# A change to a kernel

A Trainium2 kernel in Tile for eight cores. Each change is traced through the code before it is run; then its result is given, and at the end why.

## The inputs

From the reference program:

~~~python
kernel_name = 'mk_seq_postln_d1_jaxref_r8_15bff9'
_drawn_inputs = setup_float32
def setup_float32(seed: int=0):
    np.random.seed(seed)
    _w = jnp.asarray
    def _L0_attn_setup():
        import jax, jax.numpy as jnp
        import numpy as np
        B, S, E, H = (2, 256, 128, 16)
        D = E // H
        key = jax.random.key(0)
        k1, k2, k3 = jax.random.split(key, 3)
        x = jax.random.normal(k1, (B, S, E), dtype=jnp.float32)
        lim_qkv = np.sqrt(6.0 / (E + 3 * E)).astype(np.float32)
        lim_out = np.sqrt(6.0 / (E + E)).astype(np.float32)
        w_qkv = jax.random.uniform(k2, (E, 3 * E), jnp.float32, -lim_qkv, lim_qkv)
        w_out = jax.random.uniform(k3, (E, E), jnp.float32, -lim_out, lim_out)
        return {'x': x, 'w_qkv': w_qkv, 'w_out': w_out}
    _L0_attn_in = _L0_attn_setup()
    def _L0_ffn_setup():
        import jax, jax.numpy as jnp
        import numpy as np
        B, S = (4, 256)
        D_MODEL, D_FF, N_EXPERTS, TOP_K = (128, 512, 8, 2)
        T = B * S
        CAPACITY_FACTOR, MIN_CAP = (1.25, 4)
        CAP = max(int(CAPACITY_FACTOR * (T * TOP_K / N_EXPERTS)), MIN_CAP)
        key = jax.random.key(0)
        ks = jax.random.split(key, 6)
        def w(k, shape, fan):
            return jax.random.normal(k, shape, jnp.float32) * fan ** (-0.5)
        return {'x': jax.random.normal(ks[0], (B, S, D_MODEL), jnp.float32), 'Wr': w(ks[1], (D_MODEL, N_EXPERTS), D_MODEL), 'W1': w(ks[2], (N_EXPERTS, D_MODEL, D_FF), D_MODEL), 'b1': jnp.zeros((N_EXPERTS, D_FF), jnp.float32), 'W2': w(ks[3], (N_EXPERTS, D_FF, D_MODEL), D_FF), 'b2': jnp.zeros((N_EXPERTS, D_MODEL), jnp.float32), 'fw1': w(ks[4], (D_MODEL, D_FF), D_MODEL), 'fb1': jnp.zeros((D_FF,), jnp.float32), 'fw2': w(ks[5], (D_FF, D_MODEL), D_FF), 'fb2': jnp.zeros((D_MODEL,), jnp.float32)}
    _L0_ffn_in = _L0_ffn_setup()
    _d = {'L0_attn_x': _L0_attn_in['x'], 'L0_attn_w_qkv': _L0_attn_in['w_qkv'], 'L0_attn_w_out': _L0_attn_in['w_out'], 'L0_ffn_Wr': _L0_ffn_in['Wr'], 'L0_ffn_W1': _L0_ffn_in['W1'], 'L0_ffn_b1': _L0_ffn_in['b1'], 'L0_ffn_W2': _L0_ffn_in['W2'], 'L0_ffn_b2': _L0_ffn_in['b2'], 'L0_ffn_fw1': _L0_ffn_in['fw1'], 'L0_ffn_fb1': _L0_ffn_in['fb1'], 'L0_ffn_fw2': _L0_ffn_in['fw2'], 'L0_ffn_fb2': _L0_ffn_in['fb2']}
    _x0 = _d['L0_attn_x']
    _d['L0_attn_x'] = jax.random.normal(jax.random.fold_in(jax.random.key(0), 1), (16, 512, 128), dtype=_x0.dtype)
    del _x0
    return _d
def setup_float32(seed=0):
    import zlib
    import numpy as np
    out = dict(_drawn_inputs(seed))
    spreads = {'L0_ffn_b1': (0.0, 0.46),
     'L0_ffn_b2': (0.0, 0.316),
     'L0_ffn_fb1': (0.0, 0.1),
     'L0_ffn_fb2': (0.0, 0.1)}
    factors = {}
    for name, (base, spread) in spreads.items():
        noise = np.random.default_rng([zlib.crc32(name.encode()), seed]).standard_normal(out[name].shape)
        drawn = base * np.exp(spread * noise) if base else spread * noise
        out[name] = jnp.asarray(drawn.astype(out[name].dtype))
    for name, factor in factors.items():
        out[name] = (out[name] * factor).astype(out[name].dtype)
    return out
def setup_inputs():
    return {k: jnp.asarray(v).astype(jnp.bfloat16) for k, v in setup_float32(0).items()}
~~~

## The kernel

This version passes the check below.

~~~python
import numpy as np
import ml_dtypes
from concourse import bass, mybir
from concourse.libnrt import (
    TRN2_NUM_CORES_PER_NODE,
    PhysicalAddress,
    get_dma_mask_from_physical,
    logical_to_physical_core_id,
)
F32 = mybir.dt.float32
BF = mybir.dt.bfloat16
I32 = mybir.dt.int32
ACTF = mybir.ActivationFunctionType
OP = mybir.AluOpType
AX = mybir.AxisListType
POOL = mybir.EngineType.Pool
H, D, E, S, F = 16, 8, 128, 512, 512
GROUPS = [list(range(8))]
def input_shard_spec():
    return {}
CAP = 320
NS = 324
BIG = 16384.0
CBW, CFW = 768 + NS + 128, 20
PW = 545
SAFE = 64.0
BURST = 8
FORCE_OFF = False
SCALE = float(1.0 / np.sqrt(np.float32(8.0)))
def _consts():
    ident = np.eye(128)
    onesw = np.zeros((128, 4, 32))
    for i in range(4):
        onesw[:, i, 8 * i : 8 * i + 8] = 1.0
    kk, mm = np.meshgrid(np.arange(128), np.arange(128), indexing="ij")
    after = (kk > mm).astype(float)
    before = (kk < mm).astype(float)
    iota = np.broadcast_to(np.arange(NS) - 160.0, (128, NS))
    cb = np.concatenate(
        [ident, onesw.reshape(128, 128), after, before, BIG * ident, np.ones((128, 128)), iota, (kk // 8 == mm // 8)], axis=1
    ).astype(ml_dtypes.bfloat16)
    p = np.arange(128)
    cf = np.zeros((128, 20), np.float32)
    for i in range(4):
        cf[:, i] = ((p % 32) // 8 == i)
    cf[:, 4:12] = np.arange(8)
    cf[:, 12:20] = 384.0 * np.arange(8) - BIG - 1.0
    return cb, cf
def slow_path(nc, tc, ins, out, cb_d, cf_d):
    x_d = ins["L0_attn_x"]
    with tc.sbuf_pool(name="s_c", bufs=1) as cp, tc.sbuf_pool(name="s_w", bufs=2) as wk, tc.psum_pool(
        name="s_p", bufs=1
    ) as pm, tc.psum_pool(name="s_q", bufs=2) as pq:
        def const(shape, dtype, name, src):
            t = cp.tile(shape, dtype, name="s_" + name)
            nc.sync.dma_start(out=t[:], in_=src)
            return t
        cb = const([128, CBW], BF, "cb", cb_d[:, :])
        cf = const([128, CFW], F32, "cf", cf_d[:, :])
        wqkv = const([128, 384], BF, "wqkv", ins["L0_attn_w_qkv"][:, :])
        wo = const([128, 128], BF, "wo", ins["L0_attn_w_out"][:, :])
        wr = const([128, 8], BF, "wr", ins["L0_ffn_Wr"][:, :])
        w1 = cp.tile([128, 9, 512], BF, name="s_w1")
        w2 = cp.tile([128, 9, 4, 128], BF, name="s_w2")
        b1 = cp.tile([128, 9, 4], BF, name="s_b1")
        b2 = cp.tile([1, 9, 128], BF, name="s_b2")
        for e in range(9):
            a, b_, c_, d_ = (
                (ins["L0_ffn_W1"][e, :, :], ins["L0_ffn_b1"][e, :], ins["L0_ffn_W2"][e, :, :], ins["L0_ffn_b2"][e, :])
                if e < 8
                else (ins["L0_ffn_fw1"][:, :], ins["L0_ffn_fb1"][:], ins["L0_ffn_fw2"][:, :], ins["L0_ffn_fb2"][:])
            )
            nc.sync.dma_start(out=w1[:, e, :], in_=a)
            nc.sync.dma_start(out=b1[:, e, :], in_=b_.rearrange("(c p) -> p c", p=128))
            nc.sync.dma_start(out=w2[:, e, :, :], in_=c_.rearrange("(c p) d -> p c d", p=128))
            nc.sync.dma_start(out=b2[:, e, :], in_=d_.rearrange("(o d) -> o d", o=1))
        b1f = cp.tile([128, 9, 4], F32, name="s_b1f")
        nc.vector.tensor_copy(b1f[:], b1[:])
        ident, before, ones, bigid = cb[:, 0:128], cb[:, 384:512], cb[:, 640:768], cb[:, 512:640]
        ones_row = cb[0:1, 640:768]
        cs = cp.tile([128, 8], F32, name="s_cs")
        csp = pm.tile([128, 8], F32, tag="s_small", name="s_csp")
        nc.tensor.matmul(csp[:], ones, wr[:], start=True, stop=True)
        nc.vector.tensor_copy(cs[:], csp[:])
        wop = pm.tile([128, 128], BF, tag="s_tr", name="s_wop")
        nc.tensor.transpose(wop[:], wo[:], ident)
        woT = cp.tile([128, 128], BF, name="s_woT")
        nc.vector.tensor_copy(woT[:], wop[:])
        wwp = pm.tile([128, 8], F32, tag="s_small", name="s_wwp")
        nc.tensor.matmul(wwp[:], woT[:], wr[:], start=True, stop=True)
        wowr = cp.tile([128, 8], BF, name="s_wowr")
        nc.vector.tensor_copy(wowr[:], wwp[:])
        carry = cp.tile([128, 8], F32, name="s_carry")
        nc.vector.memset(carry[:], 0.0)
        xT = cp.tile([128, 512], BF, name="s_xT")
        kT = cp.tile([128, 512], BF, name="s_kT")
        V = cp.tile([128, 4, 128], BF, name="s_V")
        def norm(z, o):
            st = wk.tile([128, 6], F32, tag="s_st", name="s_st")
            mv = wk.tile([128, 2], F32, tag="s_mv", name="s_mv")
            rs = wk.tile([128, 1], F32, tag="s_rs", name="s_rs")
            nc.vector.bn_stats(st[:], z)
            nc.vector.bn_aggr(mv[:], st[:])
            nc.vector.tensor_scalar(rs[:], mv[:, 1:2], 1e-5, None, op0=OP.add)
            nc.scalar.activation(rs[:], rs[:], ACTF.Sqrt)
            nc.vector.reciprocal(rs[:], rs[:])
            nc.vector.tensor_scalar(o, z, mv[:, 0:1], rs[:], op0=OP.subtract, op1=OP.mult)
            return mv, rs
        with tc.For_i(0, 16, 1) as b:
            xb = wk.tile([128, 4, 128], BF, tag="s_xb", name="s_xb")
            nc.sync.dma_start(out=xb[:], in_=x_d[bass.ds(b, 1), :, :].rearrange("o (c p) e -> p (o c) e", p=128))
            tp = pq.tile([128, 4, 128], BF, tag="s_t4", name="s_xtp")
            for c in range(4):
                nc.tensor.transpose(tp[:, c, :], xb[:, c, :], ident)
            nc.vector.tensor_copy(xT[:], tp[:].rearrange("p c d -> p (c d)"))
            kp = pq.tile([128, 512], F32, tag="s_big", name="s_kp")
            nc.tensor.matmul(kp[:], wqkv[:, 128:256], xT[:], start=True, stop=True)
            nc.vector.tensor_copy(kT[:], kp[:])
            vp = pq.tile([128, 4, 128], F32, tag="s_big", name="s_vp")
            for c in range(4):
                nc.tensor.matmul(vp[:, c, :], xT[:, c * 128 : (c + 1) * 128], wqkv[:, 256:384], start=True, stop=True)
            nc.vector.tensor_copy(V[:], vp[:])
            with tc.For_i(0, 4, 1) as q:
                rows = bass.ds(q * 128, 128)
                xq = wk.tile([128, 128], BF, tag="s_xq", name="s_xq")
                nc.sync.dma_start(out=xq[:], in_=x_d[bass.ds(b, 1), rows, :].rearrange("o p e -> p (o e)"))
                tr = pm.tile([128, 128], BF, tag="s_tr", name="s_xqp")
                nc.tensor.transpose(tr[:], xq[:], ident)
                xqT = wk.tile([128, 128], BF, tag="s_xqT", name="s_xqT")
                nc.vector.tensor_copy(xqT[:], tr[:])
                qp = pm.tile([128, 128], F32, tag="s_acc", name="s_qp")
                nc.tensor.matmul(qp[:], wqkv[:, 0:128], xqT[:], start=True, stop=True)
                qm = wk.tile([128, 4, 128], BF, tag="s_qm", name="s_qm")
                for i in range(4):
                    nc.vector.tensor_scalar(qm[:, i, :], qp[:], cf[:, i : i + 1], None, op0=OP.mult)
                on = wk.tile([128, 128], BF, tag="s_on", name="s_on")
                for h in range(16):
                    g, i = h // 4, h % 4
                    sc = pq.tile([128, 512], F32, tag="s_big", name="s_sc")
                    nc.tensor.matmul(
                        sc[:], qm[32 * g : 32 * g + 32, i, :], kT[32 * g : 32 * g + 32, :], start=True, stop=True
                    )
                    mx = wk.tile([128, 1], F32, tag="s_mx", name="s_mx")
                    nc.vector.tensor_reduce(mx[:], sc[:], axis=AX.X, op=OP.max)
                    nc.vector.tensor_scalar(mx[:], mx[:], -SCALE, None, op0=OP.mult)
                    p = wk.tile([128, 4, 128], BF, tag="s_pr", name="s_pr")
                    sm = wk.tile([128, 1], F32, tag="s_sm", name="s_sm")
                    nc.scalar.activation(
                        p[:].rearrange("p c t -> p (c t)"), sc[:], ACTF.Exp, bias=mx[:], scale=SCALE, accum_out=sm[:]
                    )
                    nc.vector.reciprocal(sm[:], sm[:])
                    tp2 = pq.tile([128, 4, 128], BF, tag="s_t4", name="s_ptp")
                    for c in range(4):
                        nc.tensor.transpose(tp2[:, c, :], p[:, c, :], ident)
                    pT = wk.tile([128, 4, 128], BF, tag="s_pT", name="s_pT")
                    nc.vector.tensor_copy(pT[:], tp2[:])
                    av = pm.tile([128, 8], F32, tag="s_small", name="s_av")
                    for c in range(4):
                        nc.tensor.matmul(av[:], pT[:, c, :], V[:, c, 8 * h : 8 * h + 8], start=c == 0, stop=c == 3)
                    nc.vector.tensor_scalar(on[:, 8 * h : 8 * h + 8], av[:], sm[:], None, op0=OP.mult)
                tr2 = pm.tile([128, 128], BF, tag="s_tr", name="s_onp")
                nc.tensor.transpose(tr2[:], on[:], ident)
                onT = wk.tile([128, 128], BF, tag="s_onT", name="s_onT")
                nc.vector.tensor_copy(onT[:], tr2[:])
                z = pm.tile([128, 128], F32, tag="s_acc", name="s_z")
                nc.tensor.matmul(z[:], xqT[:], ident, start=True, stop=False)
                nc.tensor.matmul(z[:], onT[:], wo[:], start=False, stop=True)
                x1 = wk.tile([128, 128], BF, tag="s_x1", name="s_x1")
                mv, rs = norm(z[:], x1[:])
                lg = pm.tile([128, 8], F32, tag="s_small", name="s_lg")
                nc.tensor.matmul(lg[:], xqT[:], wr[:], start=True, stop=False)
                nc.tensor.matmul(lg[:], onT[:], wowr[:], start=False, stop=True)
                L = wk.tile([128, 8], F32, tag="s_L", name="s_L")
                t8 = wk.tile([128, 8], F32, tag="s_t8", name="s_t8")
                nc.vector.tensor_scalar(t8[:], cs[:], mv[:, 0:1], None, op0=OP.mult)
                nc.vector.tensor_tensor(L[:], lg[:], t8[:], op=OP.subtract)
                nc.vector.tensor_scalar(L[:], L[:], rs[:], None, op0=OP.mult)
                m8 = wk.tile([128, 8], F32, tag="s_m8", name="s_m8")
                i8 = wk.tile([128, 8], mybir.dt.uint32, tag="s_i8", name="s_i8")
                i8f = wk.tile([128, 8], F32, tag="s_i8f", name="s_i8f")
                nc.vector.max(m8[:], L[:])
                nc.vector.max_index(i8[:], m8[:], L[:])
                nc.vector.tensor_copy(i8f[:], i8[:])
                ex = wk.tile([128, 8], F32, tag="s_ex", name="s_ex")
                nc.vector.tensor_scalar(t8[:], m8[:], m8[:, 0:1], None, op0=OP.subtract)
                Z = wk.tile([128, 2], F32, tag="s_Z", name="s_Z")
                nc.scalar.activation(ex[:], t8[:], ACTF.Exp, accum_out=Z[:, 0:1])
                nc.vector.tensor_tensor(Z[:, 1:2], ex[:, 0:1], ex[:, 1:2], op=OP.add)
                nc.vector.tensor_scalar(Z[:, 0:1], Z[:, 0:1], 1e-9, None, op0=OP.mult)
                nc.vector.tensor_tensor(Z[:, 0:1], Z[:, 0:1], Z[:, 1:2], op=OP.max)
                nc.vector.reciprocal(Z[:, 0:1], Z[:, 0:1])
                nc.vector.tensor_scalar(ex[:], ex[:], Z[:, 0:1], None, op0=OP.mult)
                oh = wk.tile([128, 2, 8], F32, tag="s_oh", name="s_oh")
                W = wk.tile([128, 9], F32, tag="s_W", name="s_W")
                for u in range(2):
                    nc.vector.tensor_scalar(oh[:, u, :], cf[:, 4:12], i8f[:, u : u + 1], None, op0=OP.is_equal)
                A = wk.tile([128, 8], BF, tag="s_A", name="s_A")
                nc.vector.tensor_tensor(A[:], oh[:, 0, :], oh[:, 1, :], op=OP.add)
                nc.vector.tensor_scalar(W[:, 0:8], oh[:, 0, :], ex[:, 0:1], None, op0=OP.mult)
                nc.vector.scalar_tensor_tensor(W[:, 0:8], oh[:, 1, :], ex[:, 1:2], W[:, 0:8], op0=OP.mult, op1=OP.add)
                nfb = wk.tile([128, 1], F32, tag="s_nfb", name="s_nfb")
                nc.vector.memset(nfb[:], 1.0)
                for e in range(8):
                    E_ = wk.tile([128, 1], BF, tag="s_E", name="s_E")
                    nc.vector.tensor_tensor(E_[:], A[:, e : e + 1], nfb[:], op=OP.mult)
                    rk = pm.tile([128, 2], F32, tag="s_small", name="s_rk")
                    nc.tensor.matmul(rk[:, 0:1], bigid, E_[:], start=True, stop=False)
                    nc.tensor.matmul(rk[:, 0:1], before, E_[:], start=False, stop=False)
                    nc.tensor.matmul(rk[:, 0:1], ident, E_[:], start=False, stop=True)
                    nc.tensor.matmul(rk[:, 1:2], ones, E_[:], start=True, stop=True)
                    le = wk.tile([128, 1], F32, tag="s_le", name="s_le")
                    nc.vector.tensor_scalar(
                        le[:], rk[:, 0:1], carry[:, e : e + 1], BIG + CAP, op0=OP.add, op1=OP.is_le
                    )
                    nc.vector.tensor_tensor(nfb[:], nfb[:], le[:], op=OP.mult)
                    nc.vector.tensor_tensor(carry[:, e : e + 1], carry[:, e : e + 1], rk[:, 1:2], op=OP.add)
                nc.vector.tensor_scalar(W[:, 0:8], W[:, 0:8], nfb[:], None, op0=OP.mult)
                nc.vector.tensor_scalar(W[:, 8:9], nfb[:], -1.0, 1.0, op0=OP.mult, op1=OP.add)
                tr3 = pm.tile([128, 128], BF, tag="s_tr", name="s_x1p")
                nc.tensor.transpose(tr3[:], x1[:], ident)
                x1T = wk.tile([128, 128], BF, tag="s_x1T", name="s_x1T")
                nc.vector.tensor_copy(x1T[:], tr3[:])
                acc = wk.tile([128, 128], F32, tag="s_accs", name="s_accs")
                nc.vector.tensor_copy(acc[:], x1[:])
                for e in range(9):
                    hp = pq.tile([128, 4, 128], F32, tag="s_big", name="s_hp")
                    hT = wk.tile([128, 4, 128], BF, tag="s_hT", name="s_hT")
                    for f in range(4):
                        nc.tensor.matmul(hp[:, f, :], w1[:, e, f * 128 : (f + 1) * 128], x1T[:], start=True, stop=True)
                        nc.scalar.activation(hT[:, f, :], hp[:, f, :], ACTF.Gelu, bias=b1f[:, e, f : f + 1])
                    yp = pm.tile([128, 128], F32, tag="s_acc", name="s_yp")
                    nc.tensor.matmul(yp[:], ones_row, b2[:, e, :], start=True, stop=False)
                    for f in range(4):
                        nc.tensor.matmul(yp[:], hT[:, f, :], w2[:, e, f, :], start=False, stop=f == 3)
                    nc.vector.scalar_tensor_tensor(
                        acc[:], yp[:], W[:, e : e + 1], acc[:], op0=OP.mult, op1=OP.add
                    )
                o = wk.tile([128, 128], BF, tag="s_o", name="s_o")
                norm(acc[:], o[:])
                nc.sync.dma_start(out=out[bass.ds(b, 1), rows, :].rearrange("o p e -> p (o e)"), in_=o[:])
def kernel(tc, ins, outs):
    nc = tc.nc
    out = outs[0]
    cb_np, cf_np = _consts()
    cb_d = nc.inline_tensor(cb_np, name="cb")
    cf_d = nc.inline_tensor(cf_np, name="cf")
    table = nc.dram_tensor("ytable", (1024, 384), BF)
    with tc.sbuf_pool(name="flag", bufs=1) as fp:
        flag = fp.tile([1, 1], I32, name="flag")
        with tc.manual_schedule(engines={mybir.EngineType.Activation}):
            fast_path(nc, tc, ins, out, cb_d, cf_d, table, flag)
        if not FORCE_OFF:
            go = nc.values_load(flag[:], min_val=0, max_val=1)
            with tc.If(go > 0):
                slow_path(nc, tc, ins, out, cb_d, cf_d)
def bc(ap, axis, n):
    dims = [tuple(d) for d in ap.ap]
    dims.insert(axis, (0, n))
    return bass.AP(ap.tensor, ap.offset, dims)
def to_rank0(arm):
    first = arm.logical - arm.logical % 8
    phys = [logical_to_physical_core_id(first + r, arm.node_id_4, trn_type="TRN2") for r in range(8)]
    return PhysicalAddress.from_phys(phys[0]).pnc, [get_dma_mask_from_physical(s, phys[0]) for s in phys]
def fast_path(nc, tc, ins, out, cb_d, cf_d, table, flag):
    with tc.sbuf_pool(name="const", bufs=1) as cp, tc.sbuf_pool(name="sm", bufs=3) as sm, tc.sbuf_pool(
        name="work", bufs=2
    ) as wk, tc.sbuf_pool(name="pp", bufs=4) as pp, tc.psum_pool(name="sc", bufs=1) as scp, tc.psum_pool(
        name="av", bufs=2
    ) as avp, tc.psum_pool(name="ms", bufs=2) as msp:
        pid = nc.sync.partition_id()
        x_sb = [cp.tile([128, 4, 128], BF, name=f"x{b}") for b in range(2)]
        nc.sync.dma_start(
            out=x_sb[0][:], in_=ins["L0_attn_x"][bass.ds(pid, 1), :, :].rearrange("o (p c) e -> p (o c) e", c=4)
        )
        cb = cp.tile([128, CBW], BF, name="cbt")
        nc.scalar.dma_start(out=cb[:, 0:256], in_=cb_d[:, 0:256])
        wqkv = cp.tile([128, 384], BF, name="wqkv")
        nc.scalar.dma_start(out=wqkv[:], in_=ins["L0_attn_w_qkv"][:, :])
        cf = cp.tile([128, CFW], F32, name="cft")
        nc.scalar.dma_start(out=cf[:], in_=cf_d[:, :])
        def load(shape, name, src):
            t = cp.tile(shape, BF, name=name)
            nc.sync.dma_start(out=t[:], in_=src)
            return t
        nc.sync.dma_start(
            out=x_sb[1][:], in_=ins["L0_attn_x"][bass.ds(pid + 8, 1), :, :].rearrange("o (p c) e -> p (o c) e", c=4)
        )
        nc.sync.dma_start(out=cb[:, 256:CBW], in_=cb_d[:, 256:CBW])
        wo = load([128, 128], "wo", ins["L0_attn_w_out"][:, :])
        wr = load([128, 8], "wr", ins["L0_ffn_Wr"][:, :])
        fw1 = load([128, 512], "fw1", ins["L0_ffn_fw1"][:, :])
        fw2 = load([128, 4, 128], "fw2", ins["L0_ffn_fw2"][:, :].rearrange("(c p) d -> p c d", p=128))
        fb1 = load([128, 4], "fb1", ins["L0_ffn_fb1"][:].rearrange("(c p) -> p c", p=128))
        fb2 = load([1, 128], "fb2", ins["L0_ffn_fb2"][:].rearrange("(o d) -> o d", o=1))
        own = bass.ds(pid, 1)
        W1 = load([128, 512], "W1", ins["L0_ffn_W1"][own, :, :].rearrange("o p f -> p (o f)"))
        W2 = load([128, 4, 128], "W2", ins["L0_ffn_W2"][own, :, :].rearrange("o (c p) d -> p (o c) d", p=128))
        b1 = load([128, 4], "b1", ins["L0_ffn_b1"][own, :].rearrange("o (c p) -> p (o c)", p=128))
        b2 = load([1, 128], "b2", ins["L0_ffn_b2"][own, :])
        pidv = nc.vector.partition_id()
        ident = cb[:, 0:128]
        onesw = cb[:, 128:256].rearrange("p (i c) -> p i c", i=4)
        after, before, bigid = cb[:, 256:384], cb[:, 384:512], cb[:, 512:640]
        ones = cb[:, 640:768]
        ones_row = cb[0:1, 640:768]
        iota = cb[:, 768 : 768 + NS]
        hsum = cb[:, 768 + NS : 896 + NS]
        eidx, ebase = cf[:, 4:12], cf[:, 12:20]
        vw = []
        for b in range(2):
            t = cp.tile([128, 16, 128], BF, name=f"vw{b}")
            nc.gpsimd.memset(t[:], 0.0)
            vw.append(t)
        sc = scp.tile([128, 4, 512], F32, name="sc")
        heads = {}
        def head(b):
            ps = msp.tile([128, 512], BF, tag="ms", name=f"xtp{b}")
            for c in range(4):
                nc.tensor.transpose(ps[:, c * 128 : (c + 1) * 128], x_sb[b][:, c, :], ident)
            xT = cp.tile([128, 512], BF, name=f"xT{b}")
            nc.vector.tensor_copy(xT[:], ps[:])
            psk = msp.tile([128, 512], F32, tag="ms", name=f"kp{b}")
            nc.tensor.matmul(psk[:], wqkv[:, 128:256], xT[:], start=True, stop=True)
            psq = msp.tile([128, 512], F32, tag="ms", name=f"qp{b}")
            nc.tensor.matmul(psq[:], wqkv[:, 0:128], xT[:], start=True, stop=True)
            kT = cp.tile([128, 512], BF, name=f"kT{b}")
            if b == 0:
                nc.scalar.copy(kT[:], psk[:])
            else:
                nc.vector.tensor_copy(kT[:], psk[:])
            qT = cp.tile([128, 512], BF, name=f"qT{b}")
            nc.vector.tensor_copy(qT[:], psq[:])
            qm = cp.tile([128, 4, 512], BF, name=f"qm{b}")
            for i in range(4):
                nc.vector.tensor_scalar(qm[:, i, :], qT[:], cf[:, i : i + 1], None, op0=OP.mult)
            psv = msp.tile([128, 512], F32, tag="ms", name=f"vp{b}")
            for c in range(4):
                nc.tensor.matmul(
                    psv[:, c * 128 : (c + 1) * 128], xT[:, c * 128 : (c + 1) * 128], wqkv[:, 256:384],
                    start=True, stop=True,
                )
            v = vw[b][:]
            va = bass.AP(v.tensor, v.offset, [v.ap[0], (128, 16), (40, 4), (1, 8)])
            nc.vector.tensor_copy(va, psv[:].rearrange("p (a i d) -> p a i d", i=4, d=8))
            ab = sm.tile([128, 2], F32, tag="ab", name="ab")
            nc.vector.tensor_reduce(ab[:, 0:1], qT[:], axis=AX.X, op=OP.max, apply_absolute_value=True)
            nc.vector.tensor_reduce(ab[:, 1:2], kT[:], axis=AX.X, op=OP.max, apply_absolute_value=True)
            nc.vector.tensor_tensor(bnd[:, b : b + 1], ab[:, 0:1], ab[:, 1:2], op=OP.mult)
            heads[b] = (xT, kT, qm)
        bnd = cp.tile([128, 2], F32, name="bnd")
        state = {"n": 0, "pend": None}
        class Unit:
            def __init__(self, b, c0, c1):
                self.b, self.c0, self.c1 = b, c0, c1
                self.n = (c1 - c0) * 128
                self.steps = [
                    (i, t) for i in range(0, 4, 256 // self.n) for t in range(4)
                ]
                self.ab = None
        def scores(u, step):
            xT, kT, qm = heads[u.b]
            i0, t = step
            half = state["n"] % 2
            state["n"] += 1
            dst = sc[:, :, half * 256 : half * 256 + 256]
            for ii in range(256 // u.n):
                for g in range(4):
                    nc.tensor.matmul(
                        dst[:, g, ii * u.n : (ii + 1) * u.n],
                        kT[32 * g : 32 * g + 32, t * 128 : (t + 1) * 128],
                        qm[32 * g : 32 * g + 32, i0 + ii, u.c0 * 128 : u.c1 * 128],
                        start=True, stop=True,
                    )
            p = pp.tile([128, 4, 256], BF, tag="p", name="p")
            nc.scalar.activation(p[:], dst, ACTF.Exp, scale=SCALE)
            return p
        def values(u, step, p):
            i0, t = step
            if u.ab is None:
                u.ab = avp.tile([128, 512], F32, tag="ab", name="ab")
            A, B = u.ab[:, 0 : u.n], u.ab[:, 256 : 256 + u.n]
            k = 256 // u.n
            for ii in range(k):
                i = i0 + ii
                first, last = (i == 0 and t == 0), (i == 3 and t == 3)
                for g in range(4):
                    nc.tensor.matmul(
                        A[32 * g : 32 * g + 32, :], vw[u.b][:, t * 4 + g, i * 32 : i * 32 + 32],
                        p[:, g, ii * u.n : (ii + 1) * u.n], start=first, stop=False,
                    )
                for g in range(4):
                    nc.tensor.matmul(
                        B[32 * g : 32 * g + 32, :], onesw[:, i, :], p[:, g, ii * u.n : (ii + 1) * u.n],
                        start=False, stop=last,
                    )
        def attend(u, lo=0, hi=16):
            for step in u.steps[lo:hi]:
                p = scores(u, step)
                flush()
                state["pend"] = (u, step, p)
        def flush():
            if state["pend"] is not None:
                values(*state["pend"])
                state["pend"] = None
        def rsqrt(o, var):
            shp = list(var.shape)
            v = sm.tile(shp, F32, tag="rv", name="rv")
            y = sm.tile(shp, F32, tag="ry", name="ry")
            t = sm.tile(shp, F32, tag="rt", name="rt")
            nc.vector.tensor_scalar(v[:], var, 1e-5, None, op0=OP.add)
            nc.vector.tensor_scalar(y[:].bitcast(I32), v[:].bitcast(I32), 1, None, op0=OP.arith_shift_right)
            nc.vector.tensor_scalar(
                y[:].bitcast(I32), y[:].bitcast(I32), -1.0, float(0x5F3759DF), op0=OP.mult, op1=OP.add
            )
            for it in range(3):
                nc.vector.tensor_tensor(t[:], y[:], y[:], op=OP.mult)
                nc.vector.scalar_tensor_tensor(t[:], t[:], -0.5, v[:], op0=OP.mult, op1=OP.mult)
                nc.vector.scalar_tensor_tensor(o if it == 2 else y[:], t[:], 1.5, y[:], op0=OP.add, op1=OP.mult)
        def norm(z, o, mv, rs):
            n = z.shape[1]
            st = sm.tile([128, 4, 6], F32, tag="st", name="st")
            for c in range(n):
                nc.vector.bn_stats(st[:, c, :], z[:, c, :])
            for c in range(n):
                nc.vector.bn_aggr(mv[:, c, :], st[:, c, :])
            rsqrt(rs, mv[:, :, 1])
            for c in range(n):
                nc.vector.tensor_scalar(
                    o[:, c, :], z[:, c, :], mv[:, c, 0:1], rs[:, c : c + 1], op0=OP.subtract, op1=OP.mult
                )
        mv1 = [cp.tile([128, 4, 2], F32, name=f"mv{b}") for b in range(2)]
        rs1 = [cp.tile([128, 4], F32, name=f"rs{b}") for b in range(2)]
        pay = cp.tile([128, PW], BF, name="pay")
        x1 = [pay[:, 0:512].rearrange("p (c d) -> p c d", c=4), cp.tile([128, 4, 128], BF, name="x1b")[:]]
        x1T = [cp.tile([128, 512], BF, name=f"x1T{b}") for b in range(2)]
        lgs = cp.tile([128, 4, 8], F32, name="lgs")
        def post1(u):
            b, n, c0, c1 = u.b, u.n, u.c0, u.c1
            cols = slice(c0 * 128, c1 * 128)
            xT = heads[b][0]
            R = wk.tile([128, 256], F32, tag="R", name="R")
            nc.vector.reciprocal(R[:, 0:n], u.ab[:, 256 : 256 + n])
            On = wk.tile([128, 256], BF, tag="On", name="On")
            nc.vector.tensor_tensor(On[:, 0:n], u.ab[:, 0:n], R[:, 0:n], op=OP.mult)
            z = msp.tile([128, 4, 128], F32, tag="ms", name="z")
            for c in range(c0, c1):
                o = On[:, (c - c0) * 128 : (c - c0 + 1) * 128]
                nc.tensor.matmul(z[:, c - c0, :], xT[:, c * 128 : (c + 1) * 128], ident, start=True, stop=False)
                nc.tensor.matmul(z[:, c - c0, :], o, wo[:], start=False, stop=True)
                if b == 0:
                    l = z[:, 2, (c - c0) * 8 : (c - c0) * 8 + 8]
                    nc.tensor.matmul(l, xT[:, c * 128 : (c + 1) * 128], wr[:], start=True, stop=False)
                    nc.tensor.matmul(l, o, wowr[:], start=False, stop=True)
            if b == 0:
                nc.vector.tensor_copy(
                    lgs[:, c0:c1, :], z[:, 2, 0 : 8 * (c1 - c0)].rearrange("p (c e) -> p c e", e=8)
                )
            norm(z[:, 0 : c1 - c0, :], x1[b][:, c0:c1, :], mv1[b][:, c0:c1, :], rs1[b][:, c0:c1])
            ps = msp.tile([128, 512], BF, tag="ms", name="x1tp")
            for c in range(c0, c1):
                nc.tensor.transpose(ps[:, (c - c0) * 128 : (c - c0 + 1) * 128], x1[b][:, c, :], ident)
            nc.vector.tensor_copy(x1T[b][:, cols], ps[:, 0:n])
        hTs = [cp.tile([128, 4, 512], BF, name=f"hT{b}") for b in range(2)]
        def ffn1(b, c0, c1):
            n = (c1 - c0) * 128
            for f in range(4):
                hp = msp.tile([128, 512], F32, tag="ms", name="hp")
                nc.tensor.matmul(
                    hp[:, 0:n], fw1[:, f * 128 : (f + 1) * 128], x1T[b][:, c0 * 128 : c1 * 128], start=True, stop=True
                )
                nc.scalar.activation(
                    hTs[b][:, f, c0 * 128 : c1 * 128], hp[:, 0:n], ACTF.Gelu, bias=fb1f[:, f : f + 1]
                )
        def ffn2(b, c0, c1, with_x1):
            z2 = msp.tile([128, 4, 128], F32, tag="ms", name="z2")
            for c in range(c0, c1):
                d = z2[:, c - c0, :]
                cs_ = slice(c * 128, (c + 1) * 128)
                if with_x1:
                    nc.tensor.matmul(d, x1T[b][:, cs_], ident, start=True, stop=False)
                nc.tensor.matmul(d, ones_row, fb2[:], start=not with_x1, stop=False)
                for f in range(4):
                    nc.tensor.matmul(d, hTs[b][:, f, cs_], fw2[:, f, :], start=False, stop=f == 3)
            return z2[:, 0 : c1 - c0, :]
        def top2():
            L = cp.tile([128, 4, 8], F32, name="L")
            t = cp.tile([128, 4, 8], F32, name="Lt")
            nc.vector.tensor_tensor(t[:], bc(mv1[0][:, :, 0], 2, 8), bc(cs[:], 1, 4), op=OP.mult)
            nc.vector.tensor_tensor(L[:], lgs[:], t[:], op=OP.subtract)
            nc.vector.tensor_tensor(L[:], L[:], bc(rs1[0][:], 2, 8), op=OP.mult)
            m8 = cp.tile([128, 4, 8], F32, name="m8")
            i8 = cp.tile([128, 4, 8], mybir.dt.uint32, name="i8")
            i8f = cp.tile([128, 4, 8], F32, name="i8f")
            for c in range(4):
                nc.vector.max(m8[:, c, :], L[:, c, :])
            for c in range(4):
                nc.vector.max_index(i8[:, c, :], m8[:, c, :], L[:, c, :])
            nc.vector.tensor_copy(i8f[:], i8[:])
            for u in range(2):
                nc.vector.tensor_tensor(oh[u][:], bc(eidx, 1, 4), bc(i8f[:, :, u], 2, 8), op=OP.is_equal)
            A = pay[:, 512:544].rearrange("p (c e) -> p c e", c=4)
            nc.vector.tensor_tensor(A, oh[0][:], oh[1][:], op=OP.add)
            dl = cp.tile([128, 4, 8], F32, name="dl")
            nc.vector.tensor_tensor(dl[:], m8[:], bc(m8[:, :, 0], 2, 8), op=OP.subtract)
            return dl
        oh = [cp.tile([128, 4, 8], F32, name=f"oh{u}") for u in range(2)]
        w12 = cp.tile([128, 4, 2], F32, name="w12")
        def weights(m8):
            ex = cp.tile([128, 4, 8], F32, name="ex")
            nc.scalar.activation(ex[:], m8[:], ACTF.Exp)
            Z = cp.tile([128, 4], F32, name="Z")
            nc.vector.tensor_reduce(Z[:], ex[:], axis=AX.X, op=OP.add)
            s2 = cp.tile([128, 4], F32, name="s2")
            nc.vector.tensor_tensor(s2[:], ex[:, :, 0], ex[:, :, 1], op=OP.add)
            nc.vector.scalar_tensor_tensor(s2[:], Z[:], 1e-9, s2[:], op0=OP.mult, op1=OP.max)
            nc.vector.reciprocal(s2[:], s2[:])
            nc.vector.tensor_tensor(w12[:], ex[:, :, 0:2], bc(s2[:], 2, 2), op=OP.mult)
        RK = cp.tile([128, 8, 32], F32, name="RK")
        nfb = cp.tile([128, 32], F32, name="nfb")
        Tp = cp.tile([128, 8, 33], BF, name="Tp")
        every = cp.tile([128, 8, PW], BF, name="every")
        zero = cp.tile([128, 32], F32, name="zero")
        def route():
            AN = cp.tile([128, 2, 32], BF, name="AN")
            def marks(e):
                return every[:, :, 512:544].rearrange("p r (c e) -> p r c e", e=8)[:, :, :, e]
            for e in range(8):
                E_ = AN[:, e % 2, :]
                if e == 0:
                    nc.vector.tensor_copy(E_.rearrange("p (r c) -> p r c", c=4), marks(0))
                T = Tp[:, e, :]
                nc.vector.tensor_tensor_scan(T[:, 1:33], E_, zero[:], 0.0, op0=OP.add, op1=OP.add)
                rk = msp.tile([128, 32], F32, tag="ms", name="rk")
                nc.tensor.matmul(rk[:], bigid, E_, start=True, stop=False)
                nc.tensor.matmul(rk[:], after, bc(T[:, 0:32:4], 2, 4), start=False, stop=False)
                nc.tensor.matmul(rk[:], before, bc(T[:, 4:33:4], 2, 4), start=False, stop=False)
                nc.tensor.matmul(rk[:], ident, T[:, 1:33], start=False, stop=True)
                thr = BIG + CAP
                if e < 7:
                    nxt = AN[:, (e + 1) % 2, :]
                    tmp = sm.tile([128, 32], BF, tag="ant", name="ant")
                    nc.vector.tensor_tensor(
                        tmp[:].rearrange("p (r c) -> p r c", c=4), marks(e + 1),
                        nfb[:].rearrange("p (r c) -> p r c", c=4), op=OP.mult,
                    )
                    nc.vector.scalar_tensor_tensor(nxt, rk[:], thr, tmp[:], op0=OP.is_le, op1=OP.mult)
                nc.vector.scalar_tensor_tensor(nfb[:], rk[:], thr, nfb[:], op0=OP.is_le, op1=OP.mult)
                nc.vector.tensor_copy(RK[:, e, :], rk[:])
        def check_flag():
            tot = msp.tile([128, 8], F32, tag="ms", name="tot")
            nc.tensor.matmul(tot[:], ones, Tp[:, :, 32], start=True, stop=True)
            room = sm.tile([128, 8], F32, tag="room", name="room")
            cnt = sm.tile([128, 2], F32, tag="cnt", name="cnt")
            nc.vector.tensor_scalar(room[:], tot[:], float(CAP), 0.0, op0=OP.is_lt, op1=OP.add, accum_out=cnt[:, 0:1])
            nc.vector.tensor_reduce(cnt[:, 1:2], every[:, :, 544], axis=AX.X, op=OP.add)
            nc.vector.tensor_scalar(cnt[:, 0:1], cnt[:, 0:1], 1.5, None, op0=OP.is_gt)
            nc.vector.tensor_tensor(cnt[:, 0:1], cnt[:, 0:1], cnt[:, 1:2], op=OP.add)
            nc.vector.tensor_scalar(flag[:], cnt[0:1, 0:1], 0.5, None, op0=OP.is_gt)
        def expert_in():
            sv = cp.tile([128, 32], F32, name="sv")
            nc.vector.tensor_scalar(
                sv[:], RK[:, bass.ds(pidv, 1), :].rearrange("p o j -> p (o j)"), -(BIG + 161.0), None, op0=OP.add
            )
            xe = msp.tile([128, NS], F32, tag="ms", name="xe")
            for j in range(32):
                r, c = j // 4, j % 4
                o = wk.tile([128, NS], BF, tag="onehot", name="onehot", bufs=4)
                nc.vector.tensor_scalar(o[:], iota, sv[:, j : j + 1], None, op0=OP.is_equal)
                nc.tensor.matmul(xe[:], every[:, r, c * 128 : (c + 1) * 128], o[:], start=j == 0, stop=j == 31)
            xeT = cp.tile([128, NS], BF, name="xeT")
            nc.vector.tensor_copy(xeT[:], xe[:])
            return xeT
        Y = cp.tile([128, 3, 128], BF, name="Y")
        def expert_ffn(xeT):
            hT = cp.tile([128, 4, NS], BF, name="hTe")
            for f in range(4):
                hp = msp.tile([128, NS], F32, tag="ms", name="hpe")
                nc.tensor.matmul(hp[:], W1[:, f * 128 : (f + 1) * 128], xeT[:], start=True, stop=True)
                nc.scalar.activation(hT[:, f, :], hp[:], ACTF.Gelu, bias=b1f[:, f : f + 1])
            yp = msp.tile([128, 3, 128], F32, tag="ms", name="yp")
            n = NS // 3
            for u in range(3):
                nc.tensor.matmul(yp[0:n, u, :], ones_row[:, 0:n], b2[:], start=True, stop=False)
                for f in range(4):
                    nc.tensor.matmul(yp[0:n, u, :], hT[:, f, u::3], W2[:, f, :], start=False, stop=f == 3)
            nc.vector.tensor_copy(Y[0:n], yp[0:n])
        wn = cp.tile([128, 4, 2], F32, name="wn")
        fbo = cp.tile([128, 4], F32, name="fbo")
        gi = [cp.tile([128, 4], mybir.dt.uint32, name=f"gi{u}") for u in range(2)]
        yg = [cp.tile([128, 4, 128], BF, name=f"yg{u}") for u in range(2)]
        def gather_index():
            nfbo = cp.tile([128, 4], F32, name="nfbo")
            nc.vector.tensor_copy(
                nfbo[:], nfb[:].rearrange("p (r c) -> p r c", c=4)[:, bass.ds(pidv, 1), :].rearrange("p o c -> p (o c)")
            )
            rko = cp.tile([128, 8, 4], F32, name="rko")
            nc.vector.tensor_copy(
                rko[:],
                RK[:].rearrange("p e (r c) -> p e r c", c=4)[:, :, bass.ds(pidv, 1), :].rearrange("p e o c -> p e (o c)"),
            )
            nc.vector.tensor_tensor(rko[:], rko[:], bc(ebase, 2, 4), op=OP.add)
            for u in range(2):
                g = cp.tile([128, 4, 8], F32, name=f"g{u}")
                nc.vector.tensor_tensor(g[:], oh[u][:], rko[:].rearrange("p e c -> p c e"), op=OP.mult)
                gs = cp.tile([128, 4], F32, name=f"gs{u}")
                nc.vector.tensor_reduce(gs[:], g[:], axis=AX.X, op=OP.add)
                nc.vector.tensor_tensor(gi[u][:], gs[:], nfbo[:], op=OP.mult)
            nc.vector.tensor_tensor(wn[:], w12[:], bc(nfbo[:], 2, 2), op=OP.mult)
            nc.vector.tensor_scalar(fbo[:], nfbo[:], -1.0, 1.0, op0=OP.mult, op1=OP.add)
        def gather_rows():
            for c in range(4):
                for u in range(2):
                    nc.gpsimd.indirect_dma_start(
                        out=yg[u][:, c, :], out_offset=None,
                        in_=table[:, :].rearrange("r (u d) -> (r u) d", d=128),
                        in_offset=bass.IndirectOffsetOnAxis(ap=gi[u][:, c : c + 1], axis=0),
                    )
        gath = [cp.tile([128, 8, 512], BF, name=f"gath{b}") for b in range(2)]
        os_ = [cp.tile([128, 4, 128], BF, name=f"o{b}") for b in range(2)]
        def norm2(z, b, c0, c1):
            mv = sm.tile([128, 4, 2], F32, tag="mv2", name="mv2")
            rs = sm.tile([128, 4], F32, tag="rs2", name="rs2")
            norm(z, os_[b][:, c0:c1, :], mv[:, 0 : c1 - c0, :], rs[:, 0 : c1 - c0])
        def send(cc, k, b, c0, c1):
            for arm in tc.SwitchCoreId([POOL]):
                r = arm.logical % 8
                pnc, masks = to_rank0(arm)
                cc.remote_dma(
                    gath[b][:, r, c0 * 128 : c1 * 128], os_[b][:, c0:c1, :].rearrange("p c d -> p (c d)"),
                    remote_sem=cc.sems[k], pid=pnc, routing_id=arm.pa.rid, dma_engine_mask=masks[r],
                )
                if r == 0:
                    cc.wait_inc(
                        cc.sems[k], sum(m.bit_count() for m in masks), acquire=[gath[b][:, :, c0 * 128 : c1 * 128]]
                    )
        def store(b, c0, c1):
            for arm in tc.SwitchCoreId([mybir.EngineType.SP]):
                if arm.logical % 8 == 0:
                    nc.sync.dma_start(
                        out=out[8 * b : 8 * b + 8, :, :].rearrange("r (p c) e -> p r c e", c=4)[:, :, c0:c1, :],
                        in_=gath[b][:, :, c0 * 128 : c1 * 128].rearrange("p r (c e) -> p r c e", e=128),
                    )
        nc.vector.memset(nfb[:], 1.0)
        nc.vector.memset(zero[:], 0.0)
        nc.vector.memset(Tp[:], 0.0)
        nc.vector.memset(Y[:], 0.0)
        U = [Unit(0, 0, 2), Unit(0, 2, 4), Unit(1, 0, 2), Unit(1, 2, 4)]
        head(0)
        attend(U[0], 0, 8)
        rp = msp.tile([128, 512], F32, tag="ms", name="rp")
        wop = msp.tile([128, 128], BF, tag="ms", name="wop")
        nc.tensor.transpose(wop[:], wo[:], ident)
        woT = cp.tile([128, 128], BF, name="woT")
        nc.vector.tensor_copy(woT[:], wop[:])
        nc.tensor.matmul(rp[:, 0:8], ones, wr[:], start=True, stop=True)
        nc.tensor.matmul(rp[:, 8:16], woT[:], wr[:], start=True, stop=True)
        cs = cp.tile([128, 8], F32, name="cs")
        nc.vector.tensor_copy(cs[:], rp[:, 0:8])
        wowr = cp.tile([128, 8], BF, name="wowr")
        nc.vector.tensor_copy(wowr[:], rp[:, 8:16])
        fb1f = cp.tile([128, 4], F32, name="fb1f")
        nc.vector.tensor_copy(fb1f[:], fb1[:])
        b1f = cp.tile([128, 4], F32, name="b1f")
        nc.vector.tensor_copy(b1f[:], b1[:])
        attend(U[0], 8, 16)
        head(1)
        hb = cp.tile([128, 2], BF, name="hb")
        nc.vector.tensor_scalar(hb[:], bnd[:], SCALE, None, op0=OP.mult)
        bp = msp.tile([128, 2], F32, tag="ms", name="bp")
        nc.tensor.matmul(bp[:], hsum, hb[:], start=True, stop=True)
        big = cp.tile([128, 2], BF, name="big")
        nc.vector.tensor_scalar(big[:], bp[:], SAFE, None, op0=OP.is_gt)
        bp2 = msp.tile([128, 2], F32, tag="ms", name="bp2")
        nc.tensor.matmul(bp2[:], ones, big[:], start=True, stop=True)
        nc.vector.tensor_reduce(pay[:, 544:545], bp2[:], axis=AX.X, op=OP.max)
        attend(U[1], 0, 4)
        post1(U[0])
        attend(U[1], 4, 16)
        attend(U[2], 0, 4)
        post1(U[1])
        m8 = top2()
        with tc.collective(
            replica_groups=GROUPS, shared_outs=[every[:], table[:, :], gath[0][:], gath[1][:]], sems=6
        ) as cc:
            cc.remote_dma_broadcast_einops(every[:], pay[:], remote_sem=cc.sems[4], repeat="R p f -> S p R f")
            attend(U[2], 4, 8)
            weights(m8)
            attend(U[2], 8, 16)
            cc.wait_inc(cc.sems[4], 16, acquire=[every[:]])
            route()
            check_flag()
            gather_index()
            xeT = expert_in()
            attend(U[3], 0, 4)
            post1(U[2])
            attend(U[3], 4, BURST)
            expert_ffn(xeT)
            cc.remote_dma_broadcast_einops(
                table[:, :], Y[:].rearrange("p u d -> p (u d)"), remote_sem=cc.sems[5], repeat="R p f -> S (R p) f"
            )
            ffn1(0, 0, 4)
            cc.wait_inc(cc.sems[5], 16, acquire=[table[:, :]])
            gather_rows()
            attend(U[3], BURST, 16)
            flush()
            zp = ffn2(0, 0, 4, False)
            z2 = cp.tile([128, 4, 128], F32, name="z2s")
            for c in range(4):
                nc.vector.scalar_tensor_tensor(
                    z2[:, c, :], zp[:, c, :], fbo[:, c : c + 1], x1[0][:, c, :], op0=OP.mult, op1=OP.add
                )
                for u in range(2):
                    nc.vector.scalar_tensor_tensor(
                        z2[:, c, :], yg[u][:, c, :], wn[:, c, u : u + 1], z2[:, c, :], op0=OP.mult, op1=OP.add
                    )
            norm2(z2[:], 0, 0, 4)
            send(cc, 0, 0, 0, 4)
            store(0, 0, 4)
            ffn1(1, 0, 2)
            zz = ffn2(1, 0, 2, True)
            norm2(zz, 1, 0, 2)
            send(cc, 1, 1, 0, 2)
            store(1, 0, 2)
            post1(U[3])
            ffn1(1, 2, 4)
            zz = ffn2(1, 2, 4, True)
            norm2(zz, 1, 2, 4)
            send(cc, 2, 1, 2, 4)
            store(1, 2, 4)
~~~

## The check

Each version is built for the chip and then run in the instruction-level simulator with its race detector on. The run must end, and the outputs must be finite and agree with the reference within bounds. A version can fail by a data race, a semaphore race, a deadlock, NaN or inf, wrong values, a read of memory that it has not written, or a refusal by the build. The simulator fills memory that was never written with NaN and refuses most reads of bytes that still belong to an earlier tile. Tile gives a tile its slot at its first write; tiles of one tag take their slots in the order in which the code first writes them, while other ready work may be reordered; a deadlock over slots is found when the kernel is built. The race detector takes semaphore waits and drains, with what follows from them, as order. Queue order serves between TensorE's matmuls and transposes, except in the row-tile case below; on another engine it does not order a compute instruction's write after an earlier compute instruction's read, whatever the distance. It also counts as data races, when nothing orders them, two engines on one PSUM bank and 32-partition quadrant, reads included; two matmuls from different row tiles of one tiling mode into one bank and quadrant; and two Pool instructions in which different Q7 cores both read or both write the same 16 partitions, the cores being counted from each operand's start partition. A wait on an engine's compute instruction covers its earlier compute instructions. Most reads of SBUF or PSUM bytes last written under another tensor's name are refused, padding included.

## Change 1, to the kernel above

~~~diff
--- before.py
+++ after.py
@@ -349,6 +349,7 @@
             heads[b] = (xT, kT, qm)
         bnd = cp.tile([128, 2], F32, name="bnd")
         state = {"n": 0, "pend": None}
+        exps = []
         class Unit:
             def __init__(self, b, c0, c1):
                 self.b, self.c0, self.c1 = b, c0, c1
@@ -365,14 +366,21 @@
             dst = sc[:, :, half * 256 : half * 256 + 256]
             for ii in range(256 // u.n):
                 for g in range(4):
-                    nc.tensor.matmul(
+                    mm = nc.tensor.matmul(
                         dst[:, g, ii * u.n : (ii + 1) * u.n],
                         kT[32 * g : 32 * g + 32, t * 128 : (t + 1) * 128],
                         qm[32 * g : 32 * g + 32, i0 + ii, u.c0 * 128 : u.c1 * 128],
                         start=True, stop=True,
                     )
+                    if len(exps) > 0:
+                        tc.declare_no_dep(mm.ins, exps[-1], query=mybir.DependencyQuery.ANY, reason="other half")
+                    if len(exps) > 1:
+                        tc.add_manual_dep(
+                            mm.ins, exps[-2].name,
+                            mybir.DependencyInfo(mybir.DependencyClass.Sync, mybir.DependencyReason.ANTI),
+                        )
             p = pp.tile([128, 4, 256], BF, tag="p", name="p")
-            nc.scalar.activation(p[:], dst, ACTF.Exp, scale=SCALE)
+            exps.append(nc.scalar.activation(p[:], dst, ACTF.Exp, scale=SCALE).ins)
             return p
         def values(u, step, p):
             i0, t = step
~~~

### Trace

1. The diff, hunk by hunk.
   - Hunk 1 adds a Python list `exps = []`; it holds no chip memory.
   - Hunk 2 names each score matmul `mm`. From the second `scores` call it calls `tc.declare_no_dep(mm.ins, exps[-1], ...)`, and from the third `tc.add_manual_dep(mm.ins, exps[-2].name, ...)` with class Sync, reason ANTI.
   - Hunk 2 also appends each Exp activation's instruction to `exps`. The buffer involved is the PSUM tile `sc`; the tag `p` keeps its shape and 4 buffers.

2. Layout of `sc`. The line is `sc = scp.tile([128, 4, 512], F32, name="sc")`. One partition holds 4 × 512 × 4 = 8192 bytes, which is four 2 KiB banks, and index g selects bank g. The halves come from `dst = sc[:, :, half * 256 : half * 256 + 256]`, so half 0 is bytes 0 to 1023 of each of the four banks and half 1 is bytes 1024 to 2047 of the same four banks. The halves therefore differ in address but not in bank.

3. First trips. Every Unit has n = 256, so `range(256 // u.n)` runs once and a call makes four matmuls, one per g, each filling half of bank g across all 128 partitions.
   - Call 0: half 0, `exps` empty, neither call is made. Then Exp 0 reads half 0 of banks 0 to 3.
   - Call 1: half 1, `len(exps)` is 1. The matmuls write half 1 of banks 0 to 3, and `declare_no_dep` names Exp 0.
   - Call 2: half 0, no dependency on Exp 1, manual dependency on Exp 0.
   - Call 63, the last of 4 × 16: half 1, no dependency on Exp 62, manual dependency on Exp 61.

4. Is the same-half reuse still covered? Call k writes over what Exp k-2 read, and `exps[-2]` in call k is exactly Exp k-2. The Sync edge covers the write after read. The list runs across units just as `state["n"]` does, so parity and index stay aligned at unit boundaries. That question closes on the `add_manual_dep` line.

5. Does anything else order call 1's matmuls against Exp 0? The written order comes from `p = scores(u, step)`, then `flush()`, then `state["pend"] = (u, step, p)`. On TensorE that gives scores 0, scores 1, values 0, scores 2, values 1. Values 0 reads `p` and so waits for Exp 0, but it is written after scores 1; a wait there cannot hold back scores 1. The operands of scores 1 are `kT` and `qm`. Their last writers are `nc.scalar.copy(kT[:], psk[:])` and the vector multiplies, all ahead of Exp 0. Waiting on them gives no order after Exp 0.

6. Middle trip: scores 6 waits on Exp 4, and values 4, placed before scores 6, also waits only on Exp 4. Exp 5 needs scores 5 and is otherwise free to run beside scores 6. The opposite order does not hold either: Exp 5 waits for scores 5, never for scores 6. The pair is unordered in both directions.

7. Is a different half of the bank enough? The Trainium skill's PSUM page says that a different address in the same bank and 32-partition quadrant still collides between a TensorE write and a ScalarE read, disjoint columns included. The check likewise counts two engines on one bank and quadrant, reads included. Both accesses span partitions 0 to 127, so all four quadrants of all four banks overlap. Before the change, Tile's same-bank serialization put scores 1 behind Exp 0; `query=mybir.DependencyQuery.ANY` with reason "other half" removes precisely that edge. This is a finding.

8. Remaining places.
   - Row tiles: the slice `32 * g` puts row tile g into bank g in every call, so no two row tiles share a bank.
   - Deadlock: the manual edges point back to earlier Exps, and one edge is taken away. No cycle appears.
   - Pool `p`: each tile is written by its own Exp and read by its own values step, unchanged.
   - Values: the matmuls use `start=True, stop=True`, so clearing the bank's bits while the other half holds finished data changes no data there.
   - The internals of `declare_no_dep` are not printed; the calls pass instruction objects, and the manual edge passes a name.

9. Weighing. The unordered pair is present from scores 1 against Exp 0 and repeats at almost every step, whatever the timing, because the detector goes by order. A build refusal over the new calls is only a remote possibility. The forecast is a data race: a PSUM bank conflict on `sc` between a TensorE score matmul and the previous step's ScalarE Exp.

Verdict before the run: it fails with a data race (chance of passing: 4 in 100).

### Result

The version failed with a data race.

~~~text
concourse.bass_interp.WorkerRaceCondition: Worker process crashed during simulation: 1 (exit code 1), 2 (exit code 1), 3 (exit code 1), 4 (exit code 1), 5 (exit code 1), 6 (exit code 1), 7 (exit code 1), 8 (exit code 1)
Worker 1 raised bass_rust.PsumBankConflict: PSUM bank conflict (core 0): Activation READ(sc_160) and the earlier PE WRITE(sc_160) both use PSUM bank 0, partitions 0-31, and nothing orders them: the earlier instruction is PE instruction #30 and engine Activation is only synchronized with PE instructions through #28. Two engines may not access one 2048-byte PSUM bank within the same 32-partition quadrant at the same time, reads included and whether or not their bytes overlap (here partitions 0-127 on PE and 0-127 on Activation): the bank is one single-ported RAM per partition and the hardware do [cut]
Prior Instruction I-232 :  PE Matmult out=[dt.float32@sc_160_set+256:[[2048, 128], [1, 256]]] in=[dt.bfloat16@qm0_211_set:[[2048, 32], [1, 256]], dt.bfloat16@kT0_207_set+128:[[512, 32], [1, 128]]] start_tensor_calc=True stop_tensor_calc=True tile_size=(32, 128) tile_position=(0, 0) ldweights=False  layer=timed_kernel
Current Instruction I-231 : ACT Activation wait:S[PE_88]>=14 out=[dt.bfloat16@p_230_set:[[1024, 128], [1, 1024]]] in=[dt.float32@sc_160_set:[[2048, 128], [512, 4], [1, 256]], 0, 0.3535533845424652, 0] func=ActivationFunctionType.Exp  update:S[Activation_88]++1 layer=timed_kernel
Prior Instruction Traceback:
File "kernel.py", line 251, in kernel
fast_path(nc, tc, ins, out, cb_d, cf_d, table, flag)
File "kernel.py", line 657, in fast_path
~~~

## Trying a fix

Step 7 of the trace already found this fault. The PE write is instruction #30, I-232 at `sc_160_set+256`, the right half of bank 0; I-231, the Activation read, knows PE only through #28. `declare_no_dep` dropped the edge. The cure puts the halves in separate banks, keeping one row tile per bank.

~~~diff
--- before.py
+++ after.py
@@ -356,23 +356,19 @@
                 self.n = (c1 - c0) * 128
                 self.steps = [
-                    (i, t) for i in range(0, 4, 256 // self.n) for t in range(4)
+                    (i, t, h) for i in range(0, 4, 512 // self.n) for t in range(4) for h in range(2)
                 ]
                 self.ab = None
         def scores(u, step):
             xT, kT, qm = heads[u.b]
-            i0, t = step
-            half = state["n"] % 2
-            state["n"] += 1
-            dst = sc[:, :, half * 256 : half * 256 + 256]
-            for ii in range(256 // u.n):
-                for g in range(4):
+            i0, t, half = step
+            dst = sc[:, 2 * half : 2 * half + 2, :]
+            for ii in range(512 // u.n):
+                for g in range(2 * half, 2 * half + 2):
                     mm = nc.tensor.matmul(
-                        dst[:, g, ii * u.n : (ii + 1) * u.n],
+                        sc[:, g, ii * u.n : (ii + 1) * u.n],
                         kT[32 * g : 32 * g + 32, t * 128 : (t + 1) * 128],
                         qm[32 * g : 32 * g + 32, i0 + ii, u.c0 * 128 : u.c1 * 128],
                         start=True, stop=True,
                     )
-                    if len(exps) > 0:
-                        tc.declare_no_dep(mm.ins, exps[-1], query=mybir.DependencyQuery.ANY, reason="other half")
                     if len(exps) > 1:
                         tc.add_manual_dep(
@@ -380,24 +376,24 @@
                             mybir.DependencyInfo(mybir.DependencyClass.Sync, mybir.DependencyReason.ANTI),
                         )
-            p = pp.tile([128, 4, 256], BF, tag="p", name="p")
+            p = pp.tile([128, 2, 512], BF, tag="p", name="p")
             exps.append(nc.scalar.activation(p[:], dst, ACTF.Exp, scale=SCALE).ins)
             return p
         def values(u, step, p):
-            i0, t = step
+            i0, t, half = step
             if u.ab is None:
                 u.ab = avp.tile([128, 512], F32, tag="ab", name="ab")
             A, B = u.ab[:, 0 : u.n], u.ab[:, 256 : 256 + u.n]
-            k = 256 // u.n
+            k = 512 // u.n
             for ii in range(k):
                 i = i0 + ii
                 first, last = (i == 0 and t == 0), (i == 3 and t == 3)
-                for g in range(4):
+                for g in range(2 * half, 2 * half + 2):
                     nc.tensor.matmul(
                         A[32 * g : 32 * g + 32, :], vw[u.b][:, t * 4 + g, i * 32 : i * 32 + 32],
-                        p[:, g, ii * u.n : (ii + 1) * u.n], start=first, stop=False,
-                    )
-                for g in range(4):
+                        p[:, g % 2, ii * u.n : (ii + 1) * u.n], start=first, stop=False,
+                    )
+                for g in range(2 * half, 2 * half + 2):
                     nc.tensor.matmul(
-                        B[32 * g : 32 * g + 32, :], onesw[:, i, :], p[:, g, ii * u.n : (ii + 1) * u.n],
+                        B[32 * g : 32 * g + 32, :], onesw[:, i, :], p[:, g % 2, ii * u.n : (ii + 1) * u.n],
                         start=False, stop=last,
                     )
~~~

Alternate steps now use banks 0 and 1, then 2 and 3; bank g still belongs to row tile g, and a unit still has 16 steps of 1024 columns. `exps[-2]` stays the last reader of the same banks, and both tile sizes are unchanged. The new risk is in `values`: quadrants 2 and 3 start after B in quadrants 0 and 1 holds sums, so `start` must clear per quadrant, as the Trainium skill's PSUM page says it does. Chance of passing: 88 in 100.

The patched version passed the check.

The run confirms that the score writes and Exp reads are now ordered wherever they share a bank, and that the detector finds no further race; a pass in the simulator is not a run on a chip. The patch cures the fault and keeps the overlap that the change wanted. It gives up the `declare_no_dep` call; `state["n"]` is left unused. The kept manual edge was not tested alone. No other place needs mending.

## Why change 1 failed

The deciding rule is one bank and quadrant at a time for two engines, reads included, whether or not bytes overlap; the check states it, and so does the Trainium skill's PSUM page. Before the change, Tile's same-bank serialization put each score matmul behind the previous Exp. By the PSUM page a chip would be harmed too wherever the two accesses meet in time: `PSUM_COLLISION` and wrong data read. Not run on a chip.

The trace in hindsight. The forecast was right. Step 7 decided it, once step 5 had shown that nothing else orders the second call's matmuls against the first Exp. Step 8 noted that the internals of `declare_no_dep` are not printed; the result settles that doubt as far as needed: the build accepted the calls and the order was really gone. The patched version passed, so the check found no second fault in the lines that it keeps.

To carry over. When a change cancels a dependency because two engines touch different columns of one PSUM tile, work out the 2 KiB banks and quadrants of each access; disjoint columns inside one bank and quadrant still need an order between accesses of any two of TensorE, ScalarE and VectorE, reads included.
